# A change to a kernel

A Trainium2 kernel in raw Bass. Each change is traced through the code before it is run; then its result is given, and at the end why.

## The inputs

From the reference program:

~~~python
kernel_name = 'mk_conv_preact_d2_conv_nchw64_r2_238195'
~~~

The reference program's inputs, by name, type and shape:

~~~text
x: float32 [4, 32, 128, 128]
L0_conv_W_in: float32 [255, 32]
L0_conv_W_dw: float32 [85, 1, 3, 3]
L0_conv_fft_weight: float32 [85, 1, 1, 8, 5]
L0_conv_W_out: float32 [32, 85]
L1_conv_W_in: float32 [255, 32]
L1_conv_W_dw: float32 [85, 1, 3, 3]
L1_conv_fft_weight: float32 [85, 1, 1, 8, 5]
L1_conv_W_out: float32 [32, 85]
~~~

## The kernel

This version passes the check below.

~~~python
from contextlib import ExitStack
import numpy as np
import concourse.bass as bass
import concourse.mybir as mybir
F32 = mybir.dt.float32
F16 = mybir.dt.float16
I32 = mybir.dt.int32
ALU = mybir.AluOpType
ACT = mybir.ActivationFunctionType
AX = mybir.AxisListType
RMAX = bass.bass_isa.ReduceOp.max
LAYERS = 2
B, C, H, W = 4, 32, 128, 128
HID = 85
P = 8
TH, TW = 16, 8
PIX = TH * TW
STRIPS = W // TW
TPS = H // TH
POS = STRIPS * TPS
SC = (H + 2) * TW
SW = H * TW
ROWS = H // STRIPS
GC = B * HID
XS = 16.0
WS = 32.0
BS = 256.0
US = 1 / 128
SS = XS * WS
UNROLL = 2 * TPS
EPS = 1e-5
HI, LO = 0, 1
A, BB, T = range(3)
KINDS = 3
GROUPS = [((HI, 0, HI), (HI, 1, HI)),
          ((HI, 0, LO), (HI, 1, LO)),
          ((LO, 0, HI), (LO, 1, HI)),
          ((HI, -1, HI), (HI, -1, LO))]
PASSES = [(A, -1), (A, 0), (A, 1), (BB, -1), (BB, 0), (BB, 1), (T, -1)]
NPASS = len(PASSES)
ORDER = (0, 1, -1)
PROJECTIONS = 3
TAPS = 11
PLACED = PROJECTIONS + TAPS
PAIRS_HI = [(k, b) for k in (0, 1, 3) for b in range(B)]
PAIRS_LO = [(2, b) for b in range(B)]
THIRDS = [(k, b) for b in range(B) for k in range(3)]
PAIRS = len(PAIRS_HI) + len(PAIRS_LO)
FIRST_LOADS = [(PAIRS_HI[q::3], PAIRS_LO[q::3], THIRDS[q::3]) for q in range(3)]
def build(nc, x_in, w_raw, w_fft, w_out, basis, inverse, eye32, fold, y_out):
    ctx = ExitStack()
    with ctx:
        def sb(name, shape, dt=F32):
            return ctx.enter_context(nc.sbuf_tensor(name, shape, dt))
        def sem(name):
            return ctx.enter_context(nc.semaphore(name))
        x = sb("x", [128, H, W])
        xn = sb("xn", [128, H, TW + 2])
        parts = [sb(f"parts{i}", [128, 2, 3, SC], F16) for i in range(2)]
        stack = [sb(f"stack{i}", [128, KINDS, B, SC], F16) for i in range(2)]
        yo = [sb(f"yo{i}", [128, SW]) for i in range(2)]
        bas = sb("bas", [128, 2, 128], F16)
        inv = sb("inv", [128, 2, 128], F16)
        id32 = sb("id32", [128, 128])
        fold_sb = sb("fold_sb", [P * (P // 2 + 1), 128])
        raw = [sb(f"raw{i}", [128, 12 * HID]) for i in range(LAYERS)]
        win = [r[:, 0:3 * HID] for r in raw]
        wdw = [r[:, 3 * HID:] for r in raw]
        fft = [sb(f"fft{i}", [P * (P // 2 + 1), HID]) for i in range(LAYERS)]
        vh = sb("vh", [128, 9, HID], F16)
        vl = sb("vl", [128, 9, HID], F16)
        wh = sb("wh", [128, 3 * HID], F16)
        wl = sb("wl", [128, 3 * HID], F16)
        amax = sb("amax", [128, 3, LAYERS])
        amaxr = sb("amaxr", [128, 3, LAYERS])
        tops = sb("tops", [128, 2, LAYERS])
        p2 = sb("p2", [128, 2, LAYERS])
        ip2 = sb("ip2", [128, 2, LAYERS])
        cw = [sb(f"cw{i}", [128, NPASS, HID], F16) for i in range(LAYERS)]
        pw = [sb(f"pw{i}", [128, 2, HID], F16) for i in range(LAYERS)]
        weff = [sb(f"weff{i}", [128, HID]) for i in range(LAYERS)]
        wo = [sb(f"wo{i}", [HID, C]) for i in range(LAYERS)]
        gsc = [sb(f"gsc{i}", [128, 1]) for i in range(LAYERS)]
        osc = [sb(f"osc{i}", [128, 1]) for i in range(LAYERS)]
        st = sb("st", [128, 2 * STRIPS, 6])
        mv = sb("mv", [128, 2])
        ve = sb("ve", [128, 1])
        power = sb("power", [128, 1])
        nr = sb("nr", [128, 4])
        rstd = sb("rstd", [128, 1])
        uh = sb("uh", [128, 2, GC], F16)
        ul = sb("ul", [128, 2, GC], F16)
        g = sb("g", [128, 2, GC])
        y32 = sb("y32", [128, 2, GC])
        yh = sb("yh", [128, 2, GC], F16)
        yl = sb("yl", [128, 2, GC], F16)
        f = sb("f", [128, 2, GC])
        ft = sb("ft", [HID, 2, B * 128])
        def bank(name):
            return ctx.enter_context(nc.psum_tensor(name, [128, 512], F32))
        ps_s = [bank("ps_s0"), bank("ps_s1")]
        ps_u = [bank("ps_u0"), bank("ps_u1")]
        ps_g, ps_z, ps_ft, ps_o = (bank(n) for n in ("ps_g", "ps_z", "ps_ft", "ps_o"))
        s_const = sem("s_const")
        s_basis = sem("s_basis")
        s_w = [sem(f"s_w{i}") for i in range(LAYERS)]
        s_wo = sem("s_wo")
        s_x = [sem(f"s_x{i}") for i in range(STRIPS)]
        s_zero = sem("s_zero")
        s_amax = sem("s_amax")
        s_all = sem("s_all")
        s_fold = sem("s_fold")
        s_weff = sem("s_weff")
        s_chain = sem("s_chain")
        s_ready = sem("s_ready")
        s_scaled = sem("s_scaled")
        s_merged = sem("s_merged")
        s_wh = sem("s_wh")
        s_wl = sem("s_wl")
        s_vh = sem("s_vh")
        s_vl = sem("s_vl")
        s_var = sem("s_var")
        s_root = sem("s_root")
        s_power = sem("s_power")
        s_edge = sem("s_edge")
        s_xn = sem("s_xn")
        s_xh = sem("s_xh")
        s_xl = sem("s_xl")
        s_stk = [[sem(f"s_stk_{kind}{i}") for kind in ("pairs", "thirds")] for i in range(2)]
        s_first = [[sem(f"s_first_{kind}_{q}") for kind in ("pairs", "thirds")] for q in ("act", "pool")]
        s_u = sem("s_u")
        s_uh = sem("s_uh")
        s_ul = sem("s_ul")
        s_z = sem("s_z")
        s_y = sem("s_y")
        s_yh = sem("s_yh")
        s_yl = sem("s_yl")
        s_gate = sem("s_gate")
        s_gelu = sem("s_gelu")
        s_s = sem("s_s")
        s_f = sem("s_f")
        s_ftp = sem("s_ftp")
        s_ft = sem("s_ft")
        s_o = sem("s_o")
        s_res = sem("s_res")
        s_out = [sem(f"s_out{i}") for i in range(2)]
        block = ctx.enter_context(nc.Block())
        def need(eng, semaphore, value):
            if not isinstance(value, int) or value > 0:
                eng.wait_ge(semaphore, value)
        LEAD = 3
        FIRST = 4
        ITERS = (POS - LEAD - FIRST) // UNROLL - 1
        TAIL = FIRST + ITERS * UNROLL
        def schedule(eng, step):
            for i in range(-LEAD, FIRST):
                step(i, 0, True)
            with eng.Fori(0, ITERS) as it:
                for i in range(FIRST, FIRST + UNROLL):
                    step(i, it, False)
            for i in range(TAIL, POS + 4):
                step(i, 0, True)
        def live(i, offset, edge):
            return not edge or 0 <= i + offset < POS
        def staged(i, parts_of_a_strip):
            if i < FIRST:
                s, at = 1, 2 * (i + LEAD)
                mine = [p for p in (at, at + 1) if p in parts_of_a_strip.values()]
                if i == FIRST - 1:
                    mine = [p for p in parts_of_a_strip.values() if p >= at]
                return s, mine
            s, at = i // TPS + 1 + (i % TPS >= FIRST), (i - FIRST) % TPS
            return s, [parts_of_a_strip[at]] if at in parts_of_a_strip and s < STRIPS else []
        def load_pair(eng, s, load, loaded):
            k, b = load
            (part, dx, _), (part2, dx2, _) = GROUPS[k]
            src = parts[s % 2][C * b:C * b + C, part, dx + 1:dx2 + 2, :]
            if dx2 == dx:
                src = src.broadcast_to([C, 2, SC])
            eng.dma_start(stack[s % 2][C * k:C * k + C, A:BB + 1, b, :], src).then_inc(loaded, 16)
        def load_third(eng, s, load, loaded):
            k, b = load
            eng.dma_start(stack[s % 2][C * k:C * k + C, T, b, 0:SC - TW * k],
                          parts[s % 2][C * b:C * b + C, LO, 0, TW * k:SC]).then_inc(loaded, 16)
        def load_strip(eng, l, s, loads, loaded):
            hi, lo, thirds = loads
            need(eng, s_s, l * POS + (s - 1) * TPS)
            for k in (0, 1, 3):
                _, (_, dx, _) = GROUPS[k]
                eng.wait_ge(s_xh, 3 * (l * STRIPS + s) + ORDER.index(dx) + 1)
                for load in hi:
                    if load[0] == k:
                        load_pair(eng, s, load, loaded[0])
            eng.wait_ge(s_xl, 3 * (l * STRIPS + s) + ORDER.index(1) + 1)
            for load in lo:
                load_pair(eng, s, load, loaded[0])
            eng.wait_ge(s_xl, 3 * (l * STRIPS + s) + ORDER.index(-1) + 1)
            for load in thirds:
                load_third(eng, s, load, loaded[1])
        def store(sp, s):
            sp.wait_ge(s_res, (LAYERS - 1) * POS + (s + 1) * TPS)
            sp.dma_start(y_out[:, s * SW:(s + 1) * SW], yo[s % 2][:, :]).then_inc(s_out[s % 2], 16)
        @block.sync
        def _(sp):
            def load_weights(l):
                sp.dma_start(raw[l][:, :], w_raw[l]).then_inc(s_w[l], 16)
                sp.dma_start(fft[l][:, :], w_fft[l]).then_inc(s_w[l], 16)
            for s in range(STRIPS):
                if s == 1:
                    load_weights(0)
                    load_weights(1)
                    sp.dma_start(fold_sb[:, :], fold).then_inc(s_basis, 16)
                sp.dma_start(x[:, ROWS * s:ROWS * s + ROWS, :].rearrange("p r w -> p (r w)"),
                             x_in[:, ROWS * W * s:ROWS * W * (s + 1)]).then_inc(s_x[s], 16)
            sp.dma_start(bas[:, :, :], basis).then_inc(s_const, 16)
            sp.dma_start(inv[:, :, :], inverse).then_inc(s_const, 16)
            sp.dma_start(id32[:, :], eye32).then_inc(s_const, 16)
            for l in range(LAYERS):
                sp.dma_start(wo[l][:, :], w_out[l]).then_inc(s_wo, 16)
            for l in range(LAYERS):
                load_strip(sp, l, 0, FIRST_LOADS[0], s_stk[0])
                for s in range(1, STRIPS):
                    load_strip(sp, l, s, (PAIRS_HI, PAIRS_LO, THIRDS), s_stk[s % 2])
                    if l == LAYERS - 1 and s >= 2:
                        store(sp, s - 2)
            for s in (STRIPS - 2, STRIPS - 1):
                store(sp, s)
            for parity in s_out:
                sp.wait_ge(parity, 16 * STRIPS // 2)
        @block.tensor
        def _(pe):
            mm = nc.tensor.matmul
            pe.wait_ge(s_basis, 16)
            for l in range(LAYERS):
                pe.wait_ge(s_w[l], 32)
                mm(ps_u[l][:, 0:HID], fold_sb[:, :], fft[l][:, :], start=True, stop=True).then_inc(s_fold, 1)
            pe.wait_ge(s_const, 48)
            for l in range(LAYERS):
                base = l * POS
                def step(i, it, edge, l=l, base=base):
                    n = base + i + UNROLL * it
                    s = ps_s[i % 2]
                    def pixels(kind, i, b, dy, rows=128):
                        at = TW * (1 + TH * (i % TPS) + dy)
                        return stack[(i // TPS) % 2][0:rows, kind, b, at:at + PIX]
                    def conv(b):
                        for m, (kind, dy) in enumerate(PASSES):
                            rows = 3 * C if kind == T else 128
                            mm(s[:, HID * b:HID * (b + 1)], pixels(kind, i, b, dy, rows), cw[l][0:rows, m, :],
                               start=(b == 0 and m == 0), stop=False)
                    def project(bank, which, i, images):
                        for b in images:
                            t = mm(bank[:, HID * b:HID * (b + 1)], pixels(A, i, b, 0), pw[l][:, which, :],
                                   start=(b == 0), stop=(b == B - 1))
                        return t
                    def stacks_loaded(s, kind):
                        def count(loads):
                            return (len(loads[0] + loads[1]), len(loads[2]))[kind]
                        usual = count((PAIRS_HI, PAIRS_LO, THIRDS))
                        strips = l * (STRIPS // 2) + s // 2 + 1 + it
                        less = 0 if s % 2 else (l + 1) * (usual - count(FIRST_LOADS[0]))
                        pe.wait_ge(s_stk[s % 2][kind], strips * (16 * usual) - 16 * less)
                        if s == 0:
                            for q in (1, 2):
                                pe.wait_ge(s_first[q - 1][kind], (l + 1) * 16 * count(FIRST_LOADS[q]))
                    if live(i, 0, edge):
                        need(pe, s_f, n - 1)
                        if i % TPS == 0:
                            stacks_loaded(i // TPS, 1)
                        if i == 0:
                            pe.wait_ge(s_ready, PLACED * (l + 1))
                            pe.wait_ge(s_wo, 16 * LAYERS)
                        conv(0)
                    if live(i, -2, edge):
                        k = i % 2
                        need(pe, s_f, n - 1)
                        need(pe, s_ft, n - 2)
                        for b in range(B):
                            t = nc.tensor.transpose(ps_ft[0:HID, b * 128:(b + 1) * 128],
                                                    f[:, k, HID * b:HID * (b + 1)], id32[:, :])
                        t.then_inc(s_ftp, 1)
                    if live(i, 0, edge):
                        need(pe, s_gelu, n)
                        project(ps_g, 1, i, range(B // 2))
                        conv(1)
                    if live(i, 3, edge):
                        if (i + 3) % TPS == 0:
                            stacks_loaded((i + 3) // TPS, 0)
                        if i == -3:
                            pe.wait_ge(s_ready, PLACED * l + PROJECTIONS)
                            pe.wait_ge(s_weff, LAYERS)
                        need(pe, s_uh, n + 2)
                        need(pe, s_ul, n + 2)
                        project(ps_u[(i + 3) % 2], 0, i + 3, range(B)).then_inc(s_u, 1)
                    if live(i, 0, edge):
                        project(ps_g, 1, i, range(B // 2, B)).then_inc(s_gate, 1)
                        conv(2)
                    if live(i, 2, edge):
                        k = i % 2
                        need(pe, s_uh, n + 3)
                        need(pe, s_y, n + 2)
                        mm(ps_z[:, 0:GC], bas[:, 0, :], uh[:, k, :], start=True, stop=False)
                        mm(ps_z[:, 0:GC], bas[:, 1, :], uh[:, k, :], start=False, stop=False)
                        need(pe, s_ul, n + 3)
                        mm(ps_z[:, 0:GC], bas[:, 0, :], ul[:, k, :], start=False, stop=True).then_inc(s_z, 1)
                    if live(i, 0, edge):
                        conv(3)
                        k = i % 2
                        need(pe, s_yh, n + 1)
                        mm(s[:, 0:GC], inv[:, 0, :], yh[:, k, :], start=False, stop=False)
                        mm(s[:, 0:GC], inv[:, 1, :], yh[:, k, :], start=False, stop=False)
                        need(pe, s_yl, n + 1)
                        mm(s[:, 0:GC], inv[:, 0, :], yl[:, k, :], start=False, stop=True).then_inc(s_s, 1)
                    if live(i, -3, edge):
                        k = (i - 3) % 2
                        need(pe, s_ft, n - 2)
                        need(pe, s_res, n - 3)
                        for b in range(B):
                            o = mm(ps_o[C * b:C * b + C, 0:128], wo[l][:, :], ft[:, k, b * 128:(b + 1) * 128],
                                   start=True, stop=True)
                        o.then_inc(s_o, 1)
                schedule(pe, step)
        @block.scalar
        def _(act):
            def arrange(l):
                def rows(group):
                    return slice(C * group, C * group + C)
                def hi_of_projection():
                    act.wait_ge(s_scaled, l + 1)
                    need(act, s_ready, PLACED * l)
                    need(act, s_wl, l)
                    nc.scalar.activation(wh[:, :], win[l], ACT.Copy).then_inc(s_wh, 1)
                def hi_of_taps():
                    act.wait_ge(s_merged, l + 1)
                    need(act, s_vl, l)
                    nc.scalar.activation(vh[:, :, :].rearrange("p t o -> p (t o)"), wdw[l], ACT.Copy).then_inc(s_vh, 1)
                def copy(dst, src):
                    nc.scalar.activation(dst, src, ACT.Copy).then_inc(s_ready, 1)
                def taps(k, kind, first):
                    _, dx, part = GROUPS[k][kind]
                    copy(cw[l][rows(k), first:first + 3, :], (vh, vl)[part][rows(k), dx + 1::3, :])
                def projections():
                    act.wait_ge(s_wh, l + 1)
                    act.wait_ge(s_wl, l + 1)
                    for k, w in ((0, wh), (1, wl), (2, wh)):
                        copy(pw[l][rows(k), :, :], w[rows(k), HID:3 * HID].rearrange("p (a o) -> p a o", a=2))
                def pairs(kind):
                    act.wait_ge(s_vh, l + 1)
                    act.wait_ge(s_vl, l + 1)
                    for k in range(4):
                        taps(k, kind, 3 * kind)
                def thirds():
                    act.wait_ge(s_vh, l + 1)
                    for k in range(3):
                        copy(cw[l][rows(k), 6, :], vh[rows(k), 3 * k, :])
                return [hi_of_projection, hi_of_taps, projections, lambda: pairs(A), lambda: pairs(BB), thirds]
            act.wait_ge(s_zero, 4 + LAYERS)
            for piece in arrange(0):
                piece()
            for l in range(LAYERS):
                base = l * POS
                pieces = arrange(1) if l == 0 else []
                def hi_part(s, it, dx, l=l):
                    act.wait_ge(s_xn, l * STRIPS + s + 2 * it + 1)
                    if dx == ORDER[0]:
                        need(act, s_s, l * POS + (s - 2 + 2 * it) * TPS + 1 if l or s > 1 else 0)
                    nc.scalar.activation(
                        parts[s % 2][:, HI, 1 + dx, TW:TW + SW].rearrange("p (r w) -> p r w", w=TW),
                        xn[:, :, 1 + dx:1 + dx + TW], ACT.Copy).then_inc(s_xh, 1)
                for dx in ORDER:
                    hi_part(0, 0, dx)
                load_strip(act, l, 0, FIRST_LOADS[1], s_first[0])
                def step(i, it, edge, l=l, base=base, pieces=pieces):
                    n = base + i + UNROLL * it
                    if live(i, -2, edge):
                        need(act, s_ftp, n - 1)
                        need(act, s_o, n - 3)
                        nc.scalar.activation(ft[:, i % 2, :], ps_ft[0:HID, 0:B * 128], ACT.Copy).then_inc(s_ft, 1)
                    if live(i, 3, edge):
                        k = (i + 3) % 2
                        need(act, s_u, n + 4)
                        need(act, s_z, n + 2)
                        nc.scalar.activation(uh[:, k, :], ps_u[k][:, 0:GC], ACT.Copy, scale=US).then_inc(s_uh, 1)
                    if live(i, 0, edge):
                        need(act, s_gate, n + 1)
                        need(act, s_f, n - 1)
                        nc.scalar.activation(g[:, i % 2, :], ps_g[:, 0:GC], ACT.Gelu,
                                             scale=gsc[l][:, 0:1]).then_inc(s_gelu, 1)
                    if live(i, 2, edge):
                        need(act, s_y, n + 3)
                        need(act, s_s, n + 1)
                        nc.scalar.activation(yh[:, i % 2, :], y32[:, i % 2, :], ACT.Copy).then_inc(s_yh, 1)
                    s, mine = staged(i, {1: 1, 3: 3, 5: 5})
                    for part in mine:
                        hi_part(s, it, ORDER[part // 2])
                    if 0 < i - TAIL <= len(pieces):
                        pieces[i - TAIL - 1]()
                schedule(act, step)
        @block.gpsimd
        def _(pool):
            nc.gpsimd.memset(power[:, :], -0.5).then_inc(s_power, 1)
            pool.wait_ge(s_power, 1)
            pool.wait_ge(s_amax, 1)
            nc.gpsimd.partition_all_reduce(amaxr[:, :, :].rearrange("p a b -> p (a b)"), amax[:, :, :].rearrange("p a b -> p (a b)"),
                                           128, RMAX).then_inc(s_all, 1)
            for l in range(LAYERS):
                base = l * POS
                pool.wait_ge(s_var, l + 1)
                nc.gpsimd.tensor_tensor(nr[:, 0:1], ve[:, :], power[:, :], ALU.pow).then_inc(s_root, 1)
                load_strip(pool, l, 0, FIRST_LOADS[2], s_first[1])
                def step(i, it, edge, base=base):
                    n = base + i + UNROLL * it
                    if live(i, 2, edge):
                        k = i % 2
                        need(pool, s_s, n + 1)
                        need(pool, s_yh, n + 3)
                        nc.gpsimd.tensor_tensor(yl[:, k, :], y32[:, k, :], yh[:, k, :], ALU.subtract).then_inc(s_yl, 1)
                schedule(pool, step)
        @block.vector
        def _(dve):
            links = [0]
            v = nc.vector
            def link(ins):
                links[0] += 1
                ins.then_inc(s_chain, 1)
                dve.wait_ge(s_chain, links[0])
            def maxima():
                for l in range(LAYERS):
                    dve.wait_ge(s_w[l], 32)
                    for k, (rows, w) in enumerate(((128, win[l]), (128, wdw[l]), (P * (P // 2 + 1), fft[l][:, :]))):
                        last = v.tensor_reduce(amax[0:rows, k, l:l + 1], w, AX.X, ALU.max,
                                               apply_absolute_value=True)
                last.then_inc(s_amax, 1)
            def scales():
                dve.wait_ge(s_all, 1)
                v.tensor_scalar(tops[:, 0, :], amaxr[:, 0, :], 1e-30, None, ALU.max)
                link(v.scalar_tensor_tensor(tops[:, 1, :], amaxr[:, 1, :], 1e-30, amaxr[:, 2, :], ALU.max, ALU.max))
                link(v.tensor_scalar(p2[:, :, :].bitcast(I32), tops[:, :, :].bitcast(I32), 0x7F800000, None,
                                     ALU.bitwise_and))
                link(v.reciprocal(ip2[:, :, :], p2[:, :, :]))
                for l in range(LAYERS):
                    v.tensor_scalar(gsc[l][:, :], p2[:, 0, l:l + 1], 1.0 / SS, None, ALU.mult)
                    v.tensor_scalar(osc[l][:, :], p2[:, 0, l:l + 1], p2[:, 1, l:l + 1], 1.0 / SS, ALU.mult, ALU.mult)
            def prepare(l):
                taps = wdw[l].rearrange("p (t o) -> p t o", t=9)
                def scale():
                    v.tensor_scalar(win[l], win[l], ip2[:, 0, l:l + 1], WS, ALU.mult,
                                    ALU.mult).then_inc(s_scaled, 1)
                def merge():
                    dve.wait_ge(s_scaled, l + 1)
                    v.scalar_tensor_tensor(taps, taps, ip2[:, 1, l:l + 1],
                                           win[l][:, None, 0:HID].broadcast_to([128, 9, HID]),
                                           ALU.mult, ALU.mult).then_inc(s_merged, 1)
                def lo_of_projection():
                    dve.wait_ge(s_wh, l + 1)
                    need(dve, s_ready, PLACED * l)
                    v.tensor_tensor(wl[:, :], win[l], wh[:, :], ALU.subtract).then_inc(s_wl, 1)
                def lo_of_taps():
                    dve.wait_ge(s_vh, l + 1)
                    v.tensor_tensor(vl[:, :, :], taps, vh[:, :, :], ALU.subtract).then_inc(s_vl, 1)
                return [scale, merge, lo_of_projection, lo_of_taps]
            def spectra():
                for l in range(LAYERS):
                    dve.wait_ge(s_fold, l + 1)
                    v.tensor_scalar(weff[l][:, :], ps_u[l][:, 0:HID], ip2[:, 1, l:l + 1], 1.0 / (BS * BS * US),
                                    ALU.mult, ALU.mult).then_inc(s_weff, 1)
            link(v.memset(amax[:, :, :], 0.0))
            for i in range(2):
                v.memset(parts[i][:, :, :, 0:TW], 0.0).then_inc(s_zero, 1)
                v.memset(parts[i][:, :, :, SC - TW:SC], 0.0).then_inc(s_zero, 1)
            for l in range(LAYERS):
                v.memset(pw[l][:, :, :], 0.0).then_inc(s_zero, 1)
            early = {1: [maxima], 6: [scales], 7: prepare(0)[:2], 9: [spectra], 10: prepare(0)[2:3],
                     11: prepare(0)[3:]}
            for s in range(STRIPS):
                for piece in early.get(s, []):
                    piece()
                dve.wait_ge(s_x[s], 16)
                for h in range(2):
                    row = ROWS * s + ROWS // 2 * h
                    last = v.bn_stats(st[:, 2 * s + h, :],
                                      x[:, row:row + ROWS // 2, :].rearrange("p r w -> p (r w)"))
            link(last)
            for l in range(LAYERS):
                base = l * POS
                link(v.bn_aggr(mv[:, :], st[:, :, :].rearrange("p a b -> p (a b)")))
                v.tensor_scalar(ve[:, :], mv[:, 1:2], EPS, None, ALU.add).then_inc(s_var, 1)
                dve.wait_ge(s_root, l + 1)
                link(v.tensor_scalar(nr[:, 1:2], nr[:, 0:1], nr[:, 0:1], ve[:, 0:1], ALU.mult, ALU.mult))
                link(v.tensor_scalar(nr[:, 2:3], nr[:, 1:2], -0.5, 1.5, ALU.mult, ALU.add))
                link(v.tensor_scalar(rstd[:, :], nr[:, 2:3], nr[:, 0:1], XS, ALU.mult, ALU.mult))
                def norm(s, it, l=l):
                    if s == 0:
                        need(dve, s_xl, 3 * l * STRIPS)
                        v.memset(xn[:, :, 0], 0.0).then_inc(s_edge, 1)
                        dve.wait_ge(s_edge, 2 * l + 1)
                    need(dve, s_xl, 3 * (l * STRIPS + s + 2 * it))
                    left, right = (1 if s == 0 else 0), TW + (1 if s == STRIPS - 1 else 2)
                    if s == STRIPS - 1:
                        v.memset(xn[:, :, right], 0.0).then_inc(s_edge, 1)
                        dve.wait_ge(s_edge, 2 * l + 2)
                    v.tensor_scalar(xn[:, :, left:right], x[:, :, bass.ds(TW * s + 2 * TW * it + left - 1, right - left)],
                                    mv[:, 0:1], rstd[:, 0:1], ALU.subtract, ALU.mult).then_inc(s_xn, 1)
                def lo_part(s, it, dx, l=l):
                    dve.wait_ge(s_xn, l * STRIPS + s + 2 * it + 1)
                    dve.wait_ge(s_xh, 3 * (l * STRIPS + s + 2 * it) + ORDER.index(dx) + 1)
                    part = parts[s % 2][:, :, 1 + dx, TW:TW + SW].rearrange("p a (r w) -> p a r w", w=TW)
                    v.tensor_tensor(part[:, LO], xn[:, :, 1 + dx:1 + dx + TW], part[:, HI],
                                    ALU.subtract).then_inc(s_xl, 1)
                def strip_stats(s, it=0):
                    for h in range(2):
                        row = H // 2 * h
                        last = v.bn_stats(st[:, bass.ds(2 * s + h + 4 * it, 1), :].rearrange("p a b -> p (a b)"),
                                          x[:, row:row + H // 2, bass.ds(TW * s + 2 * TW * it, TW)])
                    return last
                norm(0, 0)
                for dx in ORDER:
                    lo_part(0, 0, dx)
                pieces = prepare(1) if l == 0 else []
                def step(i, it, edge, l=l, base=base, pieces=pieces):
                    n = base + i + UNROLL * it
                    if live(i, -1, edge):
                        k = (i - 1) % 2
                        need(dve, s_s, n)
                        need(dve, s_gelu, n)
                        need(dve, s_ftp, n - 2)
                        v.tensor_tensor(f[:, k, :], ps_s[k][:, 0:GC], g[:, k, :], ALU.mult).then_inc(s_f, 1)
                    if live(i, -4, edge):
                        q = i - 4
                        need(dve, s_o, n - 3)
                        if l == LAYERS - 1 and q % TPS == 0:
                            need(dve, s_out[(q // TPS) % 2], 16 * (q // TPS // 2 + it))
                        xv = x[:, TH * (q % TPS):TH * (q % TPS) + TH, bass.ds(TW * (q // TPS) + 2 * TW * it, TW)]
                        at = PIX * (q % TPS)
                        yv = xv if l + 1 < LAYERS else yo[(q // TPS) % 2][:, at:at + PIX].rearrange("p (r w) -> p r w", w=TW)
                        v.scalar_tensor_tensor(yv, ps_o[:, 0:128].rearrange("p (r w) -> p r w", w=TW),
                                               osc[l][:, 0:1], xv, ALU.mult, ALU.add).then_inc(s_res, 1)
                        if l + 1 < LAYERS and i % TPS == 3:
                            dve.wait_ge(s_res, n - 3)
                            last = strip_stats(i // TPS - 1, it)
                            if i == POS + 3:
                                link(last)
                    s, mine = staged(i, {0: 0, 2: 2, 4: 4, 6: 6})
                    for part in mine:
                        if part == 0:
                            norm(s, it)
                        else:
                            lo_part(s, it, ORDER[part // 2 - 1])
                    if live(i, 3, edge):
                        k = (i + 3) % 2
                        need(dve, s_uh, n + 4)
                        need(dve, s_z, n + 2)
                        v.scalar_tensor_tensor(ul[:, k, :], ps_u[k][:, 0:GC], US, uh[:, k, :],
                                               ALU.mult, ALU.subtract).then_inc(s_ul, 1)
                    if live(i, 2, edge):
                        k = i % 2
                        need(dve, s_z, n + 3)
                        need(dve, s_yl, n + 1)
                        v.tensor_tensor(y32[:, k, :].rearrange("p (b o) -> p b o", b=B),
                                        ps_z[:, 0:GC].rearrange("p (b o) -> p b o", b=B),
                                        weff[l][:, None, :].broadcast_to([128, B, HID]),
                                        ALU.mult).then_inc(s_y, 1)
                    if 0 <= i - TAIL < len(pieces):
                        pieces[i - TAIL]()
                schedule(dve, step)
def fourier():
    yy, xx = np.meshgrid(np.arange(P), np.arange(P), indexing="ij")
    comps, sources, seen = [], [], set()
    for kh in range(P):
        for kw in range(P // 2 + 1):
            if (kh, kw) in seen:
                continue
            mirror = ((-kh) % P, (-kw) % P)
            seen |= {(kh, kw), mirror}
            theta = 2 * np.pi * (kh * yy + kw * xx) / P
            src = [(kh, kw), mirror] if kw in (0, P // 2) else [(kh, kw)]
            if mirror == (kh, kw):
                comps.append(np.cos(theta) / P)
                sources.append(src[:1])
            else:
                for wave in (np.cos(theta), np.sin(theta)):
                    comps.append(wave * np.sqrt(2) / P)
                    sources.append(src)
    assert len(comps) == P * P
    return np.stack([c.reshape(-1) for c in comps], 1), sources
def constants():
    basis, sources = fourier()
    full = np.zeros((PIX, PIX))
    for pix in range(PIX):
        r, c = divmod(pix, TW)
        full[pix, (r // P) * P * P:(r // P + 1) * P * P] = basis[(r % P) * P + c]
    full *= BS
    def split(m):
        hi = m.astype(np.float16)
        return hi, (m - hi.astype(np.float64)).astype(np.float16)
    fold = np.zeros((P * (P // 2 + 1), 128), np.float32)
    for k, src in enumerate(sources):
        for kh, kw in src:
            fold[kh * (P // 2 + 1) + kw, [k, P * P + k]] += 1.0 / len(src)
    return {"basis": np.stack(split(full), 1), "inverse": np.stack(split(full.T), 1), "eye32": np.eye(128, dtype=np.float32),
            "fold": fold}
def kernel(**inputs):
    import concourse.bacc as bacc
    from concourse.bass_utils import run_bass_kernel_spmd
    arrays = {"x": np.ascontiguousarray(np.asarray(inputs["x"]).reshape(B * C, H * W))}
    for l in range(LAYERS):
        raw = {k: np.asarray(inputs[f"L{l}_conv_{k}"]) for k in ("W_in", "W_dw", "fft_weight", "W_out")}
        w_in = np.tile(raw["W_in"].T, (B, 1))
        w_dw = np.broadcast_to(raw["W_dw"].reshape(HID, 9).T.reshape(9 * HID), (B * C, 9 * HID))
        arrays[f"w_raw{l}"] = np.ascontiguousarray(np.concatenate([w_in, w_dw], 1))
        arrays[f"w_fft{l}"] = np.ascontiguousarray(raw["fft_weight"].reshape(HID, -1).T)
        arrays[f"w_out{l}"] = np.ascontiguousarray(raw["W_out"].T)
    arrays.update(constants())
    nc = bacc.Bacc("TRN2", target_bir_lowering=False, num_devices=1)
    ap = {k: nc.dram_tensor("in_" + k, a.shape, mybir.dt.from_np(a.dtype), kind="ExternalInput").ap()
          for k, a in arrays.items()}
    y = nc.dram_tensor("out_y", (B * C, H * W), F32, kind="ExternalOutput").ap()
    per_layer = [[ap[f"{k}{l}"] for l in range(LAYERS)] for k in ("w_raw", "w_fft", "w_out")]
    build(nc, ap["x"], *per_layer, ap["basis"], ap["inverse"], ap["eye32"], ap["fold"], y)
    got = run_bass_kernel_spmd(nc, [{"in_" + k: a for k, a in arrays.items()}], core_ids=[0])
    y = got.results[0]["out_y"].reshape(B, C, STRIPS, H, TW)
    return np.ascontiguousarray(y.transpose(0, 1, 3, 2, 4)).reshape(B, C, H, W)
~~~

## The check

Each version is built for the chip and then run in the instruction-level simulator with its race detector on. The run must end, and the outputs must be finite and agree with the reference within bounds. A version can fail by a data race, a semaphore race, a deadlock, NaN or inf, wrong values, a read of memory that it has not written, or a refusal by the build. The simulator fills memory that was never written with NaN and refuses most reads of bytes that still belong to an earlier tile. The race detector takes semaphore waits and drains, with what follows from them, as order. Queue order serves between TensorE's matmuls and transposes, except in the row-tile case below; on another engine it does not order a compute instruction's write after an earlier compute instruction's read, whatever the distance. It also counts as data races, when nothing orders them, two engines on one PSUM bank and 32-partition quadrant, reads included; two matmuls from different row tiles of one tiling mode into one bank and quadrant; and two Pool instructions in which different Q7 cores both read or both write the same 16 partitions, the cores being counted from each operand's start partition. A wait on an engine's compute instruction covers its earlier compute instructions. Most reads of SBUF or PSUM bytes last written under another tensor's name are refused, padding included.

## Change 1, to the kernel above

~~~diff
--- before.py
+++ after.py
@@ -163,13 +163,10 @@
         def live(i, offset, edge):
             return not edge or 0 <= i + offset < POS
         def staged(i, parts_of_a_strip):
-            if i < FIRST:
-                s, at = 1, 2 * (i + LEAD)
-                mine = [p for p in (at, at + 1) if p in parts_of_a_strip.values()]
-                if i == FIRST - 1:
-                    mine = [p for p in parts_of_a_strip.values() if p >= at]
-                return s, mine
-            s, at = i // TPS + 1 + (i % TPS >= FIRST), (i - FIRST) % TPS
+            if i < 0:
+                at = 2 * (i + LEAD)
+                return 1, [p for p in parts_of_a_strip.values() if at <= p < at + 2 or i == -1 and p > at]
+            s, at = i // TPS + 2, i % TPS
             return s, [parts_of_a_strip[at]] if at in parts_of_a_strip and s < STRIPS else []
         def load_pair(eng, s, load, loaded):
             k, b = load
@@ -372,6 +369,9 @@
                 load_strip(act, l, 0, FIRST_LOADS[1], s_first[0])
                 def step(i, it, edge, l=l, base=base, pieces=pieces):
                     n = base + i + UNROLL * it
+                    if i < 0:
+                        for part in staged(i, {1: 1, 3: 3, 5: 5})[1]:
+                            hi_part(1, 0, ORDER[part // 2])
                     if live(i, -2, edge):
                         need(act, s_ftp, n - 1)
                         need(act, s_o, n - 3)
@@ -391,8 +391,9 @@
                         need(act, s_s, n + 1)
                         nc.scalar.activation(yh[:, i % 2, :], y32[:, i % 2, :], ACT.Copy).then_inc(s_yh, 1)
                     s, mine = staged(i, {1: 1, 3: 3, 5: 5})
-                    for part in mine:
-                        hi_part(s, it, ORDER[part // 2])
+                    if i >= 0:
+                        for part in mine:
+                            hi_part(s, it, ORDER[part // 2])
                     if 0 < i - TAIL <= len(pieces):
                         pieces[i - TAIL - 1]()
                 schedule(act, step)
~~~

### Trace

1. The diff, hunk by hunk.
   - `staged` is rewritten. Strip 1 is prepared only for `i < 0`, with part 6 folded into i=-1. For `i >= 0`, `s, at = i // TPS + 2, i % TPS`. This touches the timing of `xn`, `parts`, `s_xn`, `s_xh` and `s_xl`.
   - The scalar `step` gains a block at its head: for `i < 0` it issues `hi_part(1, 0, ...)`.
   - The loop over `mine` at the end of the scalar step is limited to `i >= 0`.
   - The vector code is not edited, but it receives the new schedule through `staged`.

2. Which part runs when?
   - Constants: POS=128, TPS=8, ITERS=121//16-1=6, TAIL=4+96=100.
   - Vector keys {0,2,4,6}: i=-3 gives part 0; i=-2 gives 2; i=-1 has at=4 and gives 4, plus 6 through `p > at`.
   - Scalar keys {1,3,5}: i=-3 gives 1; -2 gives 3; -1 gives 5 once.
   - Strip 1 therefore gets one norm, three hi parts and three lo parts.
   - At i=0..7, s=2 with at=0..7. The loop's i=4..19 carries s=2 (at 4..7), s=3, then s=4 (at 0..3). The next trip starts at i=4 with `s + 2*it` = 4 and at=4, so the wrap joins.
   - The last trip, it=5, ends at tile 99 with strip 14, at=3. The tail's i=100 is 100//8+2=14, at=4; i=104..111 is strip 15; i=112 gives 16, refused by `s < STRIPS`. Each strip is prepared exactly once and in order, so `s_xn`, `s_xh` and `s_xl` keep their old counts.

3. Are the static tests on s still right in the loop? `norm` tests `s == 0` and `s == STRIPS - 1`. The loop's static s is 2..4, reaching 14 at most; strip 15 appears only in the tail with it=0. The largest dynamic slice begins at 8*14-1=111 with width 10, inside W=128. `s % 2` is unchanged by adding `2 * it`.

4. Can the prologue deadlock, now that lo part 6 moved to i=-1 on the vector engine?
   - Vector step -1 runs `lo_part(1, 0, -1)`, which waits `s_xh` ≥ 3*1+2+1=6, before `ul` and `y32`.
   - The sixth increment comes from the scalar hi part 5 at step -1. Were it still at the end of that step, it would follow the `yh` wait `need(act, s_y, n + 3)` = 2, which vector step -1 supplies later, and that would be a cycle.
   - The new block stands at the step's head, before the waits on `s_u` and `s_y`. What precedes it is scalar step -2, whose `yh` waits `s_y` ≥ 1 from vector step -2. From other engines that step needs only `s_xh` ≥ 4 (scalar step -3 head), `s_uh` ≥ 2 (scalar step -2, before its `yh`) and `s_z` ≥ 1. The chain runs backwards only.

5. Step -3 on both engines: the scalar head waits `s_xn` ≥ 2. Vector step -3 runs `norm(1, 0)` before `need(dve, s_uh, n + 4)`, and norm needs only `s_xl` ≥ 3, which the strip 0 lo parts already give. The tensor engine's first projection needs strip 0 stacks and no strip 1 part. In layer 1 the numbers gain 48 on `s_xn` and `s_xl`, and `hi_part(1)` waits `s_s` ≥ 128-8+1=121, reached in layer 0. No loop forms.

6. Does strip 2's early start overwrite `parts[0]` while strip 0 loads still read it?
   - The scalar hi part 1 for s=2 runs at i=1 and waits `s_s` ≥ (2-2)*8+1=1.
   - That count is tile 0's final matmul. Before it, the tensor engine passed `stacks_loaded(0, 0)` at i=-3 and `stacks_loaded(0, 1)` at i=0, both with the `s_first` waits, so all three queues' loads have landed.
   - The vector's LO write at i=2 waits `s_xh` ≥ 7, incremented after that scalar wait. Both halves are ordered by semaphores.
   - Middle trip: strip 3 starts its hi part at i=9 and waits `s_s` ≥ 9; tile 8 needed strip 1's pairs (waited at i=5) and thirds (i=8). The same holds at 15: hi at i=105, `s_s` ≥ 105.

7. Can that `s_s` wait now stall for ever, being only one tile behind? In scalar step 1 the `yh` line has already waited `need(act, s_s, n + 1)` = 2 before the hi part asks for 1. The new wait is weaker than the one before it. Closed.

8. Steady dependence at i ≥ 0: vector lo at step k (2, 4, 6) waits on scalar hi at the end of step k-1. Scalar step k-1 ends after `s_y` ≥ (k-1)+3, given by vector step k-1, and `s_s` ≥ k, given by tensor step k-1. Tensor step k-1 needs `s_f`, `s_uh`, `s_ul`, `s_y`, `s_yh` and `s_yl` from earlier steps, and for gelu `n`. Nothing points to vector step k.

9. `xn` reuse: norm of strip 2 at i=0 writes `xn` after `s_xl` ≥ 6. The sixth lo part waited `s_xh` ≥ 6, so the scalar reads are covered, and the vector's own reads are ended by the `s_xl` wait. Strip 3 at i=8 needs 9, supplied at i=6. A queue alone would not order these; the waits do.

10. `x` in place: layer 0's residual writes strip q//8 with q=i-4. Norm of strip s reads columns 8s-1..8s+8, at i=8(s-2). Strip s-1 is first overwritten at i=8(s-1)+4, twelve steps later, so column 8s-1 is still the old value, and `dve.wait_ge(s_xn, ...)` in `lo_part` ends that read before the write. Preparing earlier only widens this margin. Layer 1 norms follow the linked statistics and read finished `x`.

11. SP loads: `load_strip` still waits `s_s` ≥ (s-1)*8 for the stack and `s_xh`, `s_xl` for parts. The `s_xh` and `s_xl` counts now arrive earlier, by no later than i=8(s-2)+6, while pairs are wanted at i=8s-3. The parts persist until the wait in step 6. The stack's own reuse does not depend on the changed lines.

12. Tail pieces: scalar `arrange(1)` at i=101..106 and vector `prepare(1)` at i=100..103. The hi part at i=101 (strip 14, part 5) precedes `hi_of_projection`, which waits on vector step 100. Vector step 102's lo part waits on that hi part; vector `lo_of_projection` at 102 waits on scalar 101. No reverse edge arises.

13. Weighing: no new operand form, bank or buffer is introduced. The riskiest access is the earlier write of `parts[0]` for strip 2 at tile 1, closed by `need(act, s_s, l * POS + (s - 2 + 2 * it) * TPS + 1 ...)`; the riskiest wait is lo part 6 at i=-1, closed by the block at the scalar step's head. The version should pass.

Verdict before the run: it passes the check (chance of passing: 93 in 100).

### Result

The version passed the check. It also gave the right result on a Trainium2 chip.

## Why change 1 passed

A near version deadlocked:

~~~text
DeadlockException: Deadlock detected!
simulate(): machine quiescent with 44 timeline(s) still parked — deadlock:
  core 0 I-104: parked on SemWait { wait: SyncWait { sync_type: semaphore, id: 139, ant_name: Some("s_xh"), wait_mode: sem_ge_imm, wait_value: Some(6), wait_reg: None }, receive_overhead_ns: 0 }
  core 0 I-1238: parked on SemWait { wait: SyncWait { sync_type: semaphore, id: 153, ant_name: Some("s_y"), wait_mode: sem_ge_imm, wait_value: Some(2), wait_reg: None }, receive_overhead_ns: 29 }
~~~

From that version to this one:

~~~diff
--- before.py
+++ after.py
@@ -370,4 +370,7 @@
                 def step(i, it, edge, l=l, base=base, pieces=pieces):
                     n = base + i + UNROLL * it
+                    if i < 0:
+                        for part in staged(i, {1: 1, 3: 3, 5: 5})[1]:
+                            hi_part(1, 0, ORDER[part // 2])
                     if live(i, -2, edge):
                         need(act, s_ftp, n - 1)
@@ -389,6 +392,7 @@
                         nc.scalar.activation(yh[:, i % 2, :], y32[:, i % 2, :], ACT.Copy).then_inc(s_yh, 1)
                     s, mine = staged(i, {1: 1, 3: 3, 5: 5})
-                    for part in mine:
-                        hi_part(s, it, ORDER[part // 2])
+                    if i >= 0:
+                        for part in mine:
+                            hi_part(s, it, ORDER[part // 2])
                     if 0 < i - TAIL <= len(pieces):
                         pieces[i - TAIL - 1]()
~~~

The place that could most easily break is prologue step -1. The new `staged` puts strip 1's last lo part there: `lo_part(1, 0, -1)` waits for `s_xh` ≥ 3·1+2+1 = 6, ahead of the same vector step's `y32`, whose increment raises `s_y` to 2. The sixth `s_xh` increment is the scalar engine's hi part 5, also in step -1. The block `if i < 0:` at the head of the scalar step issues it before `need(act, s_y, n + 3)`, which at n = -1 asks for 2.

The near version issued that hi part at the end of the scalar step, after the `yh` wait. Its message shows exactly these values: I-104 parked on `s_xh` ≥ 6 and I-1238 on `s_y` ≥ 2. The message does not name engines. SP's `load_strip` for strip 1 also waits for `s_xh` ≥ 6, and the tensor engine's `need(pe, s_y, n + 2)` at n = 0 for `s_y` ≥ 2, so the two lines may show waiters held up by the cycle. In the code, the vector lo part and the scalar `yh` each wait for an increment that stands behind the other. The two versions differ only in where the scalar step issues its hi parts.

The kernel before the change ran that lo part at i=0, after vector step -1 had given `s_y` = 2, so the late hi part was harmless there. The deciding rule, a cycle of semaphore waits across in-order streams, comes from the code and the message.

The trace in hindsight. Step 4 decided it: it gave both values, 6 and 2, and described the cycle that the near version met.

Step 5 is false in "The numbers gain 48 on `s_xn` and `s_xl`": `s_xl` gains 3·16 = 48, but `s_xn` gains 16, once per strip. Step 11's "by no later than i=8(s-2)+6" fails for strip 1, where it gives -2; the last lo part runs at -1, still before the pairs at i=5. Step 10's "at i=8(s-2)" and "twelve steps later" do not hold for strip 1, whose norm stays at i=-3, seven steps before strip 0 is first overwritten at i=4.

None of these touches the verdict. The pass settles the doubts about deadlock and about early reuse of `parts` and `xn` in the simulator; the chip run gave the right result.

To carry over. When a change moves a staged producer and its consumer into the same software-pipeline step on two engines, check that the producer is issued before any wait in its step which the consumer's engine satisfies only after the consumer.
